# A change to a kernel

A Trainium2 kernel in raw Bass. Each change is traced through the code before it is run; then its result is given, and at the end why.

## The inputs

From the reference program:

~~~python
kernel_name = 'mk_adaln_d2_jaxref_r8_9b3cc8'
~~~

The reference program's inputs, by name, type and shape:

~~~text
L0_attn_x: float32 [4, 1024, 128]
L0_attn_Wq: float32 [128, 128]
L0_attn_Wk: float32 [128, 128]
L0_attn_Wv: float32 [256, 128]
L0_attn_Wg: float32 [256, 128]
L0_attn_Wo: float32 [128, 256]
L0_attn_gnorm_w: float32 [64]
L0_ffn_Wm: float32 [128, 128]
L0_ffn_bm: float32 [128]
L0_ffn_expert_emb: float32 [16, 16]
L0_ffn_W1: float32 [16, 16, 64]
L0_ffn_b1: float32 [16, 64]
L0_ffn_W2: float32 [16, 64, 16]
L0_ffn_b2: float32 [16, 16]
L0_ffn_Wo: float32 [128, 128]
L0_ffn_bo: float32 [128]
L0_c: float32 [4, 128]
L0_wmod: float32 [128, 768]
L1_attn_Q: float32 [64, 128, 16]
L1_attn_K: float32 [64, 128, 16]
L1_attn_V: float32 [64, 128, 16]
L1_attn_W: float32 [128, 64, 16]
L1_ffn_w_gate: float32 [352, 128]
L1_ffn_w_up: float32 [352, 128]
L1_ffn_w_down: float32 [128, 352]
L1_c: float32 [4, 128]
L1_wmod: float32 [128, 768]
~~~

## The kernel

This version passes the check below. Parts that the changes do not touch are left out, as marked.

~~~python
from contextlib import ExitStack
import concourse.bass as bass
from concourse import mybir
F32 = mybir.dt.float32
BF16 = mybir.dt.bfloat16
U32 = mybir.dt.uint32
ALU = mybir.AluOpType
ACT = mybir.ActivationFunctionType
AX_X = mybir.AxisListType.X
ds = bass.ds
B, T, D = 4, 1024, 128
P = 128
TB = T // P
NT = B * TB
GT = 4
GW = GT * P
NG = TB // GT
EPS = 1e-5
RH, RK, RV = 4, 32, 64
RVW = RH * RV
GH, HD, NE, NI = 8, 16, 16, 64
EP = NE // 2
HW = NE * HD // 2
X_PART = (0, 0, 1, 1, 0, 2)
W_PART = (0, 1, 0, 1, 2, 0)
KX = len(X_PART) * HD
KST = KX + 3
AH, AD = 16, 64
AP = AH // 2
FI = 352
FC = (128, 128, 96)
QB = 16
ROUND = 0.5 * 1.5 * 2.0 ** 23
BELOW_HALF = 1.0 - 2.0 ** -23
BIG = 1e30
ONE = 1
def columns(*items):
    at, where = 0, {}
    for name, width in items:
        where[name] = (at, width)
        at += width
    return where, at
CONSTS, CW = columns(("ident", P), ("chunk_decay", 1), ("gnorm", 1), ("causal", P), ("rank", NE), ("pick", 2 * 32),
                     ("b2", 2), ("bm", 1))
R_CONSTS, RCW = columns(("cos", T), ("sin", T), ("decay_mask", RH * P), ("q_decay", P), ("k_decay", P),
                        ("head_block", RVW))
def freed(base, k, ring):
    return base + max(k - ring + 1, 0)
def block_model_kernel(nc, io, out, stop=4):
    ctx = ExitStack()
    with ctx:
        def sem(name):
            return ctx.enter_context(nc.semaphore(name))
        def sems(prefix, names):
            return {n: sem(prefix + n) for n in names.split()}
        def sb(name, shape, dt=F32):
            return ctx.enter_context(nc.sbuf_tensor(name, shape, dt))
        banks = ctx.enter_context(nc.psum_tensor("banks", [P, 8, 512], F32))
# ... lines 59 to 68 left out
        eps = sb("eps", [P, TB])
        eps_sum = sb("eps_sum", [P, RH])
        ARENA = 43500
        arena = sb("arena", [P, ARENA])
        class Carver:
            def __init__(self, at=0):
                self.at = at
            def __call__(self, *dims, dt=F32):
# ... lines 77 to 89 left out
        def cst(name):
            at, width = CONSTS[name]
            return const[:, at:at + width]
        ident = cst("ident")
        ident16 = sb("ident16", [P, P], BF16)
        causal16 = sb("causal16", [P, P], BF16)
        carve = Carver()
        xn = carve(NG, GT, D)
        hT = carve(NG, GW)
        PHASE = carve.at
# ... lines 100 to 104 left out
        OVER = carve.at
# ... lines 106 to 138 left out
        carve3 = Carver(PHASE)
        w_qkv = carve3(3, D)
        w_z = carve3(AP, D)
        q_pair = carve3(T)
        k_pair = carve3(T)
        v_pair = carve3(TB, 2 * AD)
        probs = carve3(4, T)
        probsT = carve3(4, T)
        yT = carve3(AP, T)
        neg_max = carve3(2 * TB)
        denom = carve3(2 * TB)
        inv_den = carve3(2 * TB)
        carve4 = Carver(PHASE)
        FW = GT * FI
# ... lines 153 to 189 left out
        delta = carve(2, D)
        assert carve.at <= W1_AT, carve.at
        def rcst(name):
            at, width = R_CONSTS[name]
            return r_const[:, at:at + width]
        parts_dram = nc.dram_tensor("parts_dram", (2 * B, P, 3, GW), BF16).ap()
        wT_dram = nc.dram_tensor("wT_dram", (2 * B, P, GW), F32).ap()
        delta_g = sb("delta_g", [P, GT, D])
        loaded = sems("loaded_", "const mod x retention experts")
        setup = sems("setup_", "pool tanh twice silu wide mm evac cols abs sign rows wo")
# ... lines 200 to 210 left out
        a = sems("a_", "xn xnT hT w wz q k v q_sb k_sb v_sb s max exp inv norm pT even odd pv y z delta x bn mv")
# ... lines 212 to 217 left out
            def __init__(self, eng, chain_sem):
                self.eng, self.sem, self.base, self.k = eng, chain_sem, 0, 0
            def at(self, base):
                self.base, self.k = base, 0
            def link(self, ins):
                ins.then_inc(self.sem, 1)
                self.k += 1
                self.eng.wait_ge(self.sem, self.base + self.k)
        def bank(n):
            return banks[:, n, :]
        def apart(eng):
            eng.sem_inc(kept_apart, 1)
        def rstd_of_batch(pool, phase, b):
            n = phase * B + b
            cols = ds(b * TB, TB)
            pool.wait_ge(stats_ready, n + 1)
            apart(pool)
            pool.tensor_tensor(rstd[:, cols], meanvar[:, cols, 1], eps[:, :], ALU.add).then_inc(var_ready, 1)
            pool.wait_ge(var_ready, n + 1)
            apart(pool)
            pool.tensor_tensor(rstd[:, cols], rstd[:, cols], minus_half[:, :], ALU.pow).then_inc(rstd_ready, 1)
        def norm_group(dve, phase, sg, b, g):
            if g == 0:
                dve.wait_ge(rstd_ready, phase * B + b + 1)
            dve.wait_ge(sg["xnT"], ONE + freed(NG * b, g, NG))
            for k in range(GT):
                tile = b * TB + g * GT + k
                dve.tensor_scalar(xn[:, g, k, :], x[:, ds(tile, 1), :], meanvar[:, ds(tile, 1), 0],
                                  rstd[:, ds(tile, 1)], ALU.subtract, ALU.mult).then_inc(sg["xn"], 1)
        def transpose_group(pe, sg, b, g, to):
            for k in range(GT):
                pe.wait_ge(sg["xn"], ONE + TB * b + GT * g + k + 1)
                last = pe.transpose(bank(to)[:, k * P:(k + 1) * P], xn[:, g, k, :], ident)
            last.then_inc(sg["xnT"], 1)
        def modulate_group(act, sg, b, g, layer, shift, scale, frm):
            act.wait_ge(sg["xnT"], ONE + NG * b + g + 1)
            apart(act)
            act.activation(hT[:, g, :], bank(frm), ACT.Identity, scale=mod_cols[:, layer, scale, ds(b, 1)],
                           bias=mod_cols[:, layer, shift, ds(b, 1)]).then_inc(sg["hT"], 1)
        def keep_stats(dve, sg, b):
            dve.wait_ge(sg["mv"], ONE + TB * b + TB)
            apart(dve)
            dve.tensor_copy(meanvar[:, ds(TB * b, TB), :], tile_meanvar[:, :, :]).then_inc(stats_ready, 1)
        def update_tile(dve, sg, n, tile, gated, t):
            dve.wait_ge(sg["delta"], ONE + n + 1)
            dve.tensor_tensor(x[:, ds(tile, 1), :], x[:, ds(tile, 1), :], gated, ALU.add).then_inc(sg["x"], 1)
            dve.wait_ge(sg["x"], ONE + n + 1)
            apart(dve)
            dve.bn_stats(tile_stats[:, t, :], x[:, ds(tile, 1), :]).then_inc(sg["bn"], 1)
            dve.wait_ge(sg["bn"], ONE + n + 1)
            apart(dve)
            dve.bn_aggr(tile_meanvar[:, t, :], tile_stats[:, t, :]).then_inc(sg["mv"], 1)
        ROUTE_STEPS = 14
        def split(dve, to, rest, frm, done, base):
            chain = Chain(dve, done)
            chain.at(ONE + base)
            chain.link(dve.tensor_copy(to[:, 0, :], frm))
            chain.link(dve.tensor_tensor(rest, frm, to[:, 0, :], ALU.subtract))
            chain.link(dve.tensor_copy(to[:, 1, :], rest))
            chain.link(dve.tensor_tensor(to[:, 2, :], rest, to[:, 1, :], ALU.subtract))
        def route_group(dve, chain, b, g):
            def by(a):
                return a.rearrange("p (n e) -> p n e", e=NE)
            n = GT * GH
            R = {k: by(v[:, g, :]) for k, v in route.items()}
            m = {k: v[:, g, :] for k, v in small.items()}
            W = {k: v.unsqueeze(2).broadcast_to([P, n, NE]) for k, v in m.items()}
# ... lines 285 to 306 left out
        QUANT_STEPS = 9
        def quantise(dve, chain, to, frm, width):
            def by(v):
                return v.rearrange("p (n q) -> p n q", q=QB)
            def small(v):
                return v[:, 0:width // QB]
            def wide(v):
                return v[:, 0:width // QB].unsqueeze(2).broadcast_to([P, width // QB, QB])
# ... lines 315 to 324 left out
        def update_group(dve, sg, frm, n, b, g, layer, row, last=False):
            group = ds(TB * b + GT * g, GT)
            gates = mod_rows[:, ds(layer * B + b, 1), row, :].broadcast_to([P, GT, D])
            dve.tensor_tensor(delta_g[:, :, :], frm.rearrange("p (k d) -> p k d", k=GT), gates, ALU.mult).then_inc(sg["delta"], 1)
            dve.wait_ge(sg["delta"], ONE + n + 1)
            dve.tensor_tensor(x[:, group, :], x[:, group, :], delta_g[:, :, :], ALU.add).then_inc(sg["x"], 1)
            dve.wait_ge(sg["x"], ONE + n + 1)
            apart(dve)
            if last:
                return
            for k in range(GT):
                dve.bn_stats(tile_stats[:, GT * g + k, :], x[:, ds(TB * b + GT * g + k, 1), :]).then_inc(sg["bn"], 1)
            dve.wait_ge(sg["bn"], ONE + GT * n + GT)
            apart(dve)
            for k in range(GT):
                dve.bn_aggr(tile_meanvar[:, GT * g + k, :], tile_stats[:, GT * g + k, :]).then_inc(sg["mv"], 1)
            if g == NG - 1:
                keep_stats(dve, sg, b)
        PIECES_BEFORE = [sum(2 * (1 + k // GT) for k in range(i)) for i in range(TB + 1)]
        PIECES = PIECES_BEFORE[TB]
        def take_turned(eng, n, i, hh):
            done = a[("even", "odd")[hh]]
            for half in range(1 + i // GT):
                w = min(GW, (i + 1) * P - half * GW)
                eng.wait_ge(a["pT"], ONE + PIECES * n + PIECES_BEFORE[i] + 2 * half + hh + 1)
                if half == 0:
                    eng.wait_ge(a["pv"], ONE + freed(TB * n, i, 2))
                to = probsT[:, 2 * (i % 2) + hh, half * GW:half * GW + w]
                if hh == 0:
                    eng.tensor_copy(to, bank(4)[:, 0:w]).then_inc(done, 1)
                else:
                    eng.activation(to, bank(5)[:, 0:w], ACT.Copy).then_inc(done, 1)
        @block.sync
        def _(sp):
            sp.dma_start(const[:, :], io["const"]).then_inc(loaded["const"], 16)
            sp.dma_start(r_const, io["r_const"]).then_inc(loaded["const"], 16)
            sp.dma_start(cT, io["cT"]).then_inc(loaded["mod"], 16)
            sp.dma_start(wmod[:, 0, :], io["wmod0"]).then_inc(loaded["mod"], 16)
            sp.dma_start(wmod[:, 1, :], io["wmod1"]).then_inc(loaded["mod"], 16)
            for b in range(B):
                sp.dma_start(x[:, b * TB:(b + 1) * TB, :],
# ... lines 366 to 395 left out
                def widen(c2, c):
                    by_expert = wT_dram[ds(c, 1)].rearrange("o (n e) t -> e (o n) t", e=NE // 2)
                    for x8 in range(NE // 2):
                        sp.dma_start(w_wide[x8 * HD:(x8 + 1) * HD, c2, :, :],
                                     by_expert[x8:x8 + 1].broadcast_to([HD, 2 * GH, GW])).then_inc(e[f"wide{c2}"], 16)
# ... lines 401 to 409 left out
            if stop >= 3:
                sp.wait_ge(e["x"], ONE + NG * B)
                sp.dma_start(w_z, io["wz"]).then_inc(a["wz"], 16)
                with sp.Fori(0, B) as b:
                    with sp.Fori(0, AP) as p:
                        sp.wait_ge(a["v"], ONE + AP * b + p)
                        sp.dma_start(w_qkv, io["qkv"][ds(p, 1)].rearrange("o c n d -> (o c) n d")).then_inc(a["w"], 16)
            if stop >= 4:
                sp.wait_ge(f["zero"], ONE + 1)
                for n, name in enumerate(("w_gate", "w_up")):
                    full = 2 * P
                    sp.dma_start(w_raw[:, 3 * P * n:3 * P * n + full].rearrange("p (c k) -> p c k", c=2),
                                 io[name][0:full, :].rearrange("(c p) k -> p c k", p=P)).then_inc(f["w"], 16)
                    sp.dma_start(w_raw[0:FI - full, 3 * P * n + full:3 * P * (n + 1)], io[name][full:FI, :]).then_inc(f["w"], 16)
                sp.dma_start(w_raw[:, 6 * P:6 * P + FI], io["w_down"]).then_inc(f["w"], 16)
# ... lines 425 to 442 left out
        def _(pool):
# ... lines 444 to 446 left out
            pool.memset(eps[:, :], EPS).then_inc(setup["pool"], 1)
            pool.memset(eps_sum[:, :], EPS * RV).then_inc(setup["pool"], 1)
            pool.wait_ge(setup["pool"], 3)
# ... lines 450 to 488 left out
            if stop >= 3:
                with pool.Fori(0, B) as b:
                    rstd_of_batch(pool, 2, b)
                    with pool.Fori(0, AP) as p:
                        for i in range(TB):
                            for hh in range(2):
                                u = 2 * i + hh
                                n = (i + 1) * P
                                pool.wait_ge(a["inv"], ONE + 2 * TB * (AP * b + p) + u + 1)
                                row = probs[:, 2 * (i % 2) + hh, 0:n]
                                pool.tensor_tensor(row, row, inv_den[:, u:u + 1].broadcast_to([P, n]), ALU.mult).then_inc(a["norm"], 1)
            if stop >= 4:
                pool.wait_ge(a["x"], ONE + NG * B)
                pool.memset(w_raw, 0.0).then_inc(f["zero"], 1)
# ... lines 503 to 505 left out
        def _(act):
# ... lines 507 to 551 left out
            if stop >= 2:
# ... lines 553 to 569 left out
                with act.Fori(0, NG * B) as c:
# ... lines 571 to 577 left out
                    act.wait_ge(e["out"], ONE + c)
                    act.activation(combT, bank(6), ACT.Copy).then_inc(e["combT"], 1)
            if stop >= 3:
                with act.Fori(0, B) as b:
                    for g in range(NG):
                        modulate_group(act, a, b, g, 1, 0, 1, g)
                    with act.Fori(0, AP) as p:
                        n = AP * b + p
                        act.wait_ge(a["q"], ONE + n + 1)
                        act.activation(q_pair, banks[:, 0:2, :].rearrange("p n t -> p (n t)"), ACT.Copy, scale=1.0 / (2 * AD)).then_inc(a["q_sb"], 1)
                        act.wait_ge(a["v"], ONE + n + 1)
                        act.activation(v_pair.rearrange("p t v -> p (t v)"), banks[:, 4:6, :].rearrange("p n t -> p (n t)"), ACT.Copy).then_inc(a["v_sb"], 1)
                        for step in range(TB + 2):
                            if step < TB:
                                for hh in range(2):
                                    u = 2 * step + hh
                                    slot = 2 * (step % 2) + hh
                                    w = (step + 1) * P
                                    act.wait_ge(a["max"], ONE + 2 * TB * n + u + 1)
                                    act.wait_ge(a["pT"], ONE + PIECES * n + PIECES_BEFORE[max(step - 1, 0)])
                                    act.activation(probs[:, slot, 0:w], banks[:, 2 * hh:2 * hh + 2, :].rearrange("p n t -> p (n t)")[:, 0:w],
                                                   ACT.Exp, bias=neg_max[:, u:u + 1], accum_out=denom[:, u:u + 1]).then_inc(a["exp"], 1)
                            if 1 <= step <= TB:
                                take_turned(act, n, step - 1, 1)
                            if step in (GT + 1, TB + 1):
                                half = step // TB
                                act.wait_ge(a["pv"], ONE + TB * n + GT * half + GT)
                                if half == 0:
                                    act.wait_ge(a["z"], ONE + 2 * b)
                                apart(act)
                                act.activation(yT[:, ds(p, 1), half * GW:(half + 1) * GW].rearrange("p o t -> p (o t)"), bank(6 + half), ACT.Copy).then_inc(a["y"], 1)
            if stop >= 4:
                for n, (to, width) in enumerate(((gateT, 3 * P), (upT, 3 * P))):
                    act.wait_ge(f["wT"], ONE + n + 1)
                    act.activation(to, bank(n)[:, 0:width], ACT.Copy).then_inc(f["wT_sb"], 1)
                act.wait_ge(f["wT"], ONE + 3)
                act.activation(downT[:, 0:2, :], bank(2)[:, 0:2 * P].rearrange("p (c n) -> p c n", c=2), ACT.Copy).then_inc(f["wT_sb"], 1)
# ... lines 615 to 633 left out
        def _(pe):
# ... lines 635 to 743 left out
                def hidden_unit(cj, u):
                    pe.wait_ge(e["gelu"], ONE + 4 * cj + u + 1)
                    for n in range(2):
                        pair = 2 * u + n
                        last = pe.matmul(bank(2 * (u % 2) + n), w1_stack[0:KST, pair * P:(pair + 1) * P],
                                         stack_flat[0:KST, ds(cj, 1), :].rearrange("k o t -> k (o t)"), start=True, stop=True)
                    last.then_inc(e["hid"], 1)
                def outputs(cj, half):
                    pe.wait_ge(e["gelu"], ONE + 2 + 4 * cj + 2 * half + 2)
                    pe.wait_ge(e["z"], ONE + 2 * cj + half + 1)
                    for n in range(4):
                        last = pe.matmul(bank(4 + half)[32 * n:32 * n + 32, :], w2_pairs[:, 4 * half + n, :],
                                         hidden[:, 2 * half + n // 2, n % 2 * GW:(n % 2 + 1) * GW], start=True, stop=True)
                    last.then_inc(e["mm2"], 1)
                def head_group(cj, last=False):
                    for half in range(2):
                        if not (last and half):
                            for u in range(2):
                                hidden_unit(cj + half, (2 * (1 - half)) + u)
                        outputs(cj, half)
# ... lines 764 to 783 left out
                def chunk(c, c2, last=False):
                    with pe.Fori(0, GH - last) as j:
                        head_group(GH * c + j)
                    if last:
                        head_group(GH * c + GH - 1, last=True)
                    combine(c, c2)
# ... lines 790 to 794 left out
            if stop >= 3:
                pe.wait_ge(e["delta"], ONE + NG * B)
                pe.wait_ge(mask16, 2)
                with pe.Fori(0, B) as b:
                    for g in range(NG):
                        pe.wait_ge(a["delta"], ONE + NG * b)
                        transpose_group(pe, a, b, g, g)
                    with pe.Fori(0, AP) as p:
                        n = AP * b + p
                        pe.wait_ge(a["hT"], ONE + NG * b + NG)
                        pe.wait_ge(a["w"], ONE + 16 * n + 16)
                        pe.wait_ge(a["exp"], ONE + 2 * TB * n)
                        for m, done in enumerate(("q", "k")):
                            for g in range(NG):
                                last = pe.matmul(bank(2 * m + g), w_qkv[:, m, :], hT[:, g, :], start=True, stop=True)
                            last.then_inc(a[done], 1)
                        pe.wait_ge(a["even"], ONE + PIECES // 2 * n)
                        pe.wait_ge(a["odd"], ONE + PIECES // 2 * n)
                        for t in range(TB):
                            last = pe.matmul(bank(4 + t // GT)[:, t % GT * P:(t % GT + 1) * P], hT[:, t // GT, t % GT * P:(t % GT + 1) * P],
                                             w_qkv[:, 2, :], start=True, stop=True)
                        last.then_inc(a["v"], 1)
                        pe.wait_ge(a["q_sb"], ONE + n + 1)
                        pe.wait_ge(a["k_sb"], ONE + n + 1)
                        for step in range(TB + 2):
                            if step < TB:
                                i = step
                                for hh in range(2):
                                    head = slice(hh * AD, (hh + 1) * AD)
                                    if i:
                                        pe.wait_ge(a["exp"], ONE + 2 * TB * n + 2 * (i - 1) + hh + 1)
                                    for at in range(0, (i + 1) * P, GW):
                                        w = min(GW, (i + 1) * P - at)
                                        pe.matmul(bank(2 * hh + at // GW)[:, 0:w], q_pair[head, i * P:(i + 1) * P], k_pair[head, at:at + w],
                                                  start=True, stop=False, skip_group_check=True)
                                    diag = i * P % GW
                                    pe.matmul(bank(2 * hh + i // GT)[:, diag:diag + P], ident16[:, :], causal16[:, :], start=False, stop=True,
                                              skip_group_check=True).then_inc(a["s"], 1)
                            if 2 <= step:
                                i = step - 2
                                if i == 0:
                                    pe.wait_ge(a["v_sb"], ONE + n + 1)
                                if i % GT == 0:
                                    pe.wait_ge(a["y"], ONE + 2 * n)
                                pe.wait_ge(a["even"], ONE + PIECES // 2 * n + PIECES_BEFORE[i + 1] // 2)
                                pe.wait_ge(a["odd"], ONE + PIECES // 2 * n + PIECES_BEFORE[i + 1] // 2)
                                for kk in range(i + 1):
                                    for hh in range(2):
                                        last = pe.matmul(bank(6 + i // GT)[hh * AD:(hh + 1) * AD, i % GT * P:(i % GT + 1) * P],
                                                         v_pair[:, kk, hh * AD:(hh + 1) * AD], probsT[:, 2 * (i % 2) + hh, kk * P:(kk + 1) * P],
                                                         start=(kk == 0), stop=(kk == i), skip_group_check=True)
                                last.then_inc(a["pv"], 1)
                            if 1 <= step <= TB:
                                i = step - 1
                                for half in range(1 + i // GT):
                                    for hh in range(2):
                                        if half == 0:
                                            pe.wait_ge(a["norm"], ONE + 2 * TB * n + 2 * i + hh + 1)
                                        pe.wait_ge(a[("even", "odd")[hh]], ONE + PIECES // 2 * n + PIECES_BEFORE[i] // 2 + half)
                                        if i == 0:
                                            pe.wait_ge(a["v_sb"], ONE + n + 1)
                                        for kk in range(GT * half, min(GT * half + GT, i + 1)):
                                            last = pe.transpose(bank(4 + hh)[:, kk % GT * P:(kk % GT + 1) * P],
                                                                probs[:, 2 * (i % 2) + hh, kk * P:(kk + 1) * P], ident)
                                        last.then_inc(a["pT"], 1)
                    pe.wait_ge(a["wz"], ONE + 16)
                    pe.wait_ge(a["y"], ONE + 2 * AP * b + 2 * AP)
                    pe.wait_ge(a["exp"], ONE + 2 * TB * AP * b + 2 * TB * AP)
                    for t in range(TB):
                        for p in range(AP):
# ... lines 865 to 912 left out
        def _(dve):
# ... lines 914 to 1000 left out
                        dve.tensor_tensor(delta[:, t % 2, :], bank(0)[:, 0:D], mod_rows[:, ds(b, 1), 0, :].rearrange("p o d -> p (o d)"), ALU.mult).then_inc(r["delta"], 1)
# ... lines 1002 to 1031 left out
            if stop >= 3:
                dve.tensor_copy(ident16[:, :], ident).then_inc(mask16, 1)
                dve.tensor_copy(causal16[:, :], cst("causal")).then_inc(mask16, 1)
                with dve.Fori(0, B) as b:
                    for g in range(NG):
                        norm_group(dve, 2, a, b, g)
                    with dve.Fori(0, AP) as p:
                        n = AP * b + p
                        dve.wait_ge(a["k"], ONE + n + 1)
                        dve.tensor_copy(k_pair, banks[:, 2:4, :].rearrange("p n t -> p (n t)")).then_inc(a["k_sb"], 1)
                        for step in range(TB + 1):
                            if step < TB:
                                for hh in range(2):
                                    u = 2 * step + hh
                                    dve.wait_ge(a["s"], ONE + 2 * TB * n + u + 1)
                                    dve.wait_ge(a["exp"], ONE + 2 * TB * n)
                                    dve.tensor_reduce(neg_max[:, u:u + 1], banks[:, 2 * hh:2 * hh + 2, :].rearrange("p n t -> p (n t)")[:, 0:(step + 1) * P],
                                                      AX_X, ALU.max, negate=True).then_inc(a["max"], 1)
                            if step >= 1:
                                take_turned(dve, n, step - 1, 0)
                            if step < TB:
                                for hh in range(2):
                                    u = 2 * step + hh
                                    dve.wait_ge(a["exp"], ONE + 2 * TB * n + u + 1)
                                    dve.wait_ge(a["norm"], ONE + 2 * TB * n)
                                    dve.reciprocal(inv_den[:, u:u + 1], denom[:, u:u + 1]).then_inc(a["inv"], 1)
# ... lines 1058 to 1073 left out
                                              rstd[:, ds(tile, 1)], ALU.subtract, ALU.mult).then_inc(f["xn"], 1)
# ... lines 1075 to 1097 left out
def kernel(**inputs):
# ... lines 1099 to 1101 left out
    def f(name):
        return np.asarray(inputs[name])
    const, r_const = np.zeros((P, CW), np.float32), np.zeros((P, RCW), np.float32)
    def put(name, a):
        to, (at, width) = (const, CONSTS[name]) if name in CONSTS else (r_const, R_CONSTS[name])
        to[:a.shape[0], at:at + width] = a
    inv = (np.float32(1.0) / np.float32(10000.0) ** (np.arange(0, RK, 2, dtype=np.float32) / np.float32(RK))).astype(np.float32)
# ... lines 1109 to 1111 left out
    put("cos", np.tile(cos, (2 * RH, 1)))
    put("sin", np.tile(np.concatenate([-sin, sin]), (RH, 1)))
# ... lines 1114 to 1124 left out
    put("rank", np.tile(NE - np.arange(NE), (P, 1)))
# ... lines 1126 to 1131 left out
    def swapped(w):
        return w.reshape(RH, 2, RK // 2, D)[:, ::-1].reshape(RH * RK, D)
# ... lines 1134 to 1166 left out
    io = {}
    for name in arrays:
        a = np.ascontiguousarray(arrays[name])
        arrays[name] = a
        io[name] = nc.dram_tensor(f"in_{name}", a.shape, mybir.dt.from_np(a.dtype), kind="ExternalInput").ap()
    out = nc.dram_tensor("out_0", (B, T, D), F32, kind="ExternalOutput").ap()
# ... lines 1173 to 1176 left out
~~~

## The check

Each version is built for the chip and then run in the instruction-level simulator with its race detector on. The run must end, and the outputs must be finite and agree with the reference within bounds. A version can fail by a data race, a semaphore race, a deadlock, NaN or inf, wrong values, a read of memory that it has not written, or a refusal by the build. The simulator fills memory that was never written with NaN and refuses most reads of bytes that still belong to an earlier tile. The race detector takes semaphore waits and drains, with what follows from them, as order. Queue order serves between TensorE's matmuls and transposes, except in the row-tile case below; on another engine it does not order a compute instruction's write after an earlier compute instruction's read, whatever the distance. It also counts as data races, when nothing orders them, two engines on one PSUM bank and 32-partition quadrant, reads included; two matmuls from different row tiles of one tiling mode into one bank and quadrant; and two Pool instructions in which different Q7 cores both read or both write the same 16 partitions, the cores being counted from each operand's start partition. A wait on an engine's compute instruction covers its earlier compute instructions. Most reads of SBUF or PSUM bytes last written under another tensor's name are refused, padding included.

## Change 1, to the kernel above

~~~diff
--- before.py
+++ after.py
@@ -66,6 +66,7 @@
         meanvar = sb("meanvar", [P, NT, 2])
         rstd = sb("rstd", [P, NT])
         minus_half = sb("minus_half", [P, TB])
+        minus_one = sb("minus_one", [P, 1])
         eps = sb("eps", [P, TB])
         eps_sum = sb("eps_sum", [P, RH])
         ARENA = 43500
@@ -137,11 +138,11 @@
         g_abs = carve(2 * B, D)
         g_sign = carve(2 * B, D)
         carve3 = Carver(PHASE)
-        w_qkv = carve3(3, D)
+        w_qkv = carve3(2, 3, D)
         w_z = carve3(AP, D)
-        q_pair = carve3(T)
-        k_pair = carve3(T)
-        v_pair = carve3(TB, 2 * AD)
+        q_pair = carve3(2, T)
+        k_pair = carve3(2, T)
+        v_pair = carve3(2, TB, 2 * AD)
         probs = carve3(4, T)
         probsT = carve3(4, T)
         yT = carve3(AP, T)
@@ -208,7 +209,7 @@
         e = sems("e_", "xn xnT hT wm t logits l0 exp parts parts_out0 parts_out1 wT_out0 wT_out1 spread w wT wT_sbuf step ones "
                        "hid gelu mm2 z comb combT out delta x bn mv w1_parts w1_rows wide0 wide1")
         e_route = sem("e_route")
-        a = sems("a_", "xn xnT hT w wz q k v q_sb k_sb v_sb s max exp inv norm pT even odd pv y z delta x bn mv")
+        a = sems("a_", "xn xnT hT w0 w1 wz proj q_sb k_sb v_sb s max exp inv norm pT even odd pv y z delta x bn mv")
         f = sems("f_", "zero w xn rows rows_q rows_qT wq wT wT_sb x_sb up tanh gated hidden hidden_q hT h_sb out delta x")
         mask16 = sem("mask16")
         f_step = sem("f_step")
@@ -342,18 +343,35 @@
                 keep_stats(dve, sg, b)
         PIECES_BEFORE = [sum(2 * (1 + k // GT) for k in range(i)) for i in range(TB + 1)]
         PIECES = PIECES_BEFORE[TB]
-        def take_turned(eng, n, i, hh):
+        def take_turned(eng, n, i, hh, prev):
             done = a[("even", "odd")[hh]]
             for half in range(1 + i // GT):
                 w = min(GW, (i + 1) * P - half * GW)
                 eng.wait_ge(a["pT"], ONE + PIECES * n + PIECES_BEFORE[i] + 2 * half + hh + 1)
                 if half == 0:
-                    eng.wait_ge(a["pv"], ONE + freed(TB * n, i, 2))
+                    eng.wait_ge(a["pv"], ONE + TB * n + i - 1 + (i == 0 and not prev))
                 to = probsT[:, 2 * (i % 2) + hh, half * GW:half * GW + w]
                 if hh == 0:
                     eng.tensor_copy(to, bank(4)[:, 0:w]).then_inc(done, 1)
                 else:
                     eng.activation(to, bank(5)[:, 0:w], ACT.Copy).then_inc(done, 1)
+        PROJECTIONS = (("q", 0), ("k", 0), ("q", 1), ("k", 1), ("v", 0), ("v", 1))
+        TAKEN_BY_SCALAR = (0, 2, 4)
+        def take_projection(eng, n, parity, m, frm):
+            name, g = PROJECTIONS[m]
+            eng.wait_ge(a["proj"], ONE + len(PROJECTIONS) * n + m + 1)
+            to = {"q": q_pair[:, parity, g * GW:(g + 1) * GW], "k": k_pair[:, parity, g * GW:(g + 1) * GW],
+                  "v": v_pair[:, parity, g * GT:(g + 1) * GT, :].rearrange("p t v -> p (t v)")}[name]
+            if m in TAKEN_BY_SCALAR:
+                eng.activation(to, bank(frm), ACT.Copy, scale=1.0 / (2 * AD) if name == "q" else 1.0).then_inc(a[name + "_sb"], 1)
+            else:
+                eng.tensor_copy(to, bank(frm)).then_inc(a[name + "_sb"], 1)
+        def pairs_of_batch(eng, b, pair):
+            pair(AP * b, 0, 0, False, 0)
+            with eng.Fori(0, AP // 2 - 1) as i:
+                pair(AP * b + 2 * i + 1, 2 * i + 1, 1, True, i + 1)
+                pair(AP * b + 2 * i + 2, 2 * i + 2, 0, True, i + 1)
+            pair(AP * b + AP - 1, AP - 1, 1, True, None)
         @block.sync
         def _(sp):
             sp.dma_start(const[:, :], io["const"]).then_inc(loaded["const"], 16)
@@ -410,10 +428,18 @@
             if stop >= 3:
                 sp.wait_ge(e["x"], ONE + NG * B)
                 sp.dma_start(w_z, io["wz"]).then_inc(a["wz"], 16)
+                def load_pair(p, parity):
+                    sp.dma_start(w_qkv[:, parity, :, :], io["qkv"][ds(p, 1)].rearrange("o c n d -> (o c) n d")).then_inc(a[f"w{parity}"], 16)
+                for parity in range(2):
+                    load_pair(parity, parity)
                 with sp.Fori(0, B) as b:
-                    with sp.Fori(0, AP) as p:
-                        sp.wait_ge(a["v"], ONE + AP * b + p)
-                        sp.dma_start(w_qkv, io["qkv"][ds(p, 1)].rearrange("o c n d -> (o c) n d")).then_inc(a["w"], 16)
+                    with sp.Fori(0, AP // 2 - 1) as i:
+                        for parity in range(2):
+                            sp.wait_ge(a["proj"], ONE + len(PROJECTIONS) * (AP * b + 2 * i + parity + 1))
+                            load_pair(2 * i + parity + 2, parity)
+                    for parity in range(2):
+                        sp.wait_ge(a["proj"], ONE + len(PROJECTIONS) * (AP * b + AP - 2 + parity + 1))
+                        load_pair(parity, parity)
             if stop >= 4:
                 sp.wait_ge(f["zero"], ONE + 1)
                 for n, name in enumerate(("w_gate", "w_up")):
@@ -444,9 +470,10 @@
             for c in counters:
                 pool.sem_inc(c, ONE)
             pool.memset(minus_half[:, :], -0.5).then_inc(setup["pool"], 1)
+            pool.memset(minus_one[:, :], -1.0).then_inc(setup["pool"], 1)
             pool.memset(eps[:, :], EPS).then_inc(setup["pool"], 1)
             pool.memset(eps_sum[:, :], EPS * RV).then_inc(setup["pool"], 1)
-            pool.wait_ge(setup["pool"], 3)
+            pool.wait_ge(setup["pool"], 4)
             pool.wait_ge(loaded["const"], 32)
             pool.memset(q_block, 0.0).then_inc(r["qzero"], 1)
             with pool.Fori(0, B) as b:
@@ -494,11 +521,15 @@
                             for hh in range(2):
                                 u = 2 * i + hh
                                 n = (i + 1) * P
+                                pool.wait_ge(a["exp"], ONE + 2 * TB * (AP * b + p) + u + 1)
+                                row = probs[:, 2 * (i % 2) + hh, 0:n]
+                                pool.tensor_tensor(inv_den[:, u:u + 1], denom[:, u:u + 1], minus_one[:, :], ALU.pow).then_inc(a["inv"], 1)
                                 pool.wait_ge(a["inv"], ONE + 2 * TB * (AP * b + p) + u + 1)
-                                row = probs[:, 2 * (i % 2) + hh, 0:n]
                                 pool.tensor_tensor(row, row, inv_den[:, u:u + 1].broadcast_to([P, n]), ALU.mult).then_inc(a["norm"], 1)
             if stop >= 4:
                 pool.wait_ge(a["x"], ONE + NG * B)
+                for parity in range(2):
+                    pool.wait_ge(a[f"w{parity}"], ONE + 16 * (AP // 2 * B + 1))
                 pool.memset(w_raw, 0.0).then_inc(f["zero"], 1)
                 with pool.Fori(0, B) as b:
                     rstd_of_batch(pool, 3, b)
@@ -581,31 +612,40 @@
                 with act.Fori(0, B) as b:
                     for g in range(NG):
                         modulate_group(act, a, b, g, 1, 0, 1, g)
-                    with act.Fori(0, AP) as p:
-                        n = AP * b + p
-                        act.wait_ge(a["q"], ONE + n + 1)
-                        act.activation(q_pair, banks[:, 0:2, :].rearrange("p n t -> p (n t)"), ACT.Copy, scale=1.0 / (2 * AD)).then_inc(a["q_sb"], 1)
-                        act.wait_ge(a["v"], ONE + n + 1)
-                        act.activation(v_pair.rearrange("p t v -> p (t v)"), banks[:, 4:6, :].rearrange("p n t -> p (n t)"), ACT.Copy).then_inc(a["v_sb"], 1)
-                        for step in range(TB + 2):
-                            if step < TB:
-                                for hh in range(2):
-                                    u = 2 * step + hh
-                                    slot = 2 * (step % 2) + hh
-                                    w = (step + 1) * P
-                                    act.wait_ge(a["max"], ONE + 2 * TB * n + u + 1)
-                                    act.wait_ge(a["pT"], ONE + PIECES * n + PIECES_BEFORE[max(step - 1, 0)])
-                                    act.activation(probs[:, slot, 0:w], banks[:, 2 * hh:2 * hh + 2, :].rearrange("p n t -> p (n t)")[:, 0:w],
-                                                   ACT.Exp, bias=neg_max[:, u:u + 1], accum_out=denom[:, u:u + 1]).then_inc(a["exp"], 1)
-                            if 1 <= step <= TB:
-                                take_turned(act, n, step - 1, 1)
-                            if step in (GT + 1, TB + 1):
-                                half = step // TB
-                                act.wait_ge(a["pv"], ONE + TB * n + GT * half + GT)
-                                if half == 0:
-                                    act.wait_ge(a["z"], ONE + 2 * b)
-                                apart(act)
-                                act.activation(yT[:, ds(p, 1), half * GW:(half + 1) * GW].rearrange("p o t -> p (o t)"), bank(6 + half), ACT.Copy).then_inc(a["y"], 1)
+                    def take_y(n, p, half):
+                        act.wait_ge(a["pv"], ONE + TB * n + GT * half + GT)
+                        apart(act)
+                        act.activation(yT[:, ds(p, 1), half * GW:(half + 1) * GW].rearrange("p o t -> p (o t)"), bank(6 + half),
+                                       ACT.Copy).then_inc(a["y"], 1)
+                    def pair(n, p, parity, prev, next_turn):
+                        for step in range(TB):
+                            for hh in range(2):
+                                u = 2 * step + hh
+                                w = (step + 1) * P
+                                act.wait_ge(a["max"], ONE + 2 * TB * n + u + 1)
+                                turned = PIECES_BEFORE[step - 1] if step else (PIECES_BEFORE[TB - 1] - PIECES if prev else 0)
+                                act.wait_ge(a["pT"], ONE + PIECES * n + turned)
+                                act.activation(probs[:, 2 * (step % 2) + hh, 0:w], banks[:, 2 * hh:2 * hh + 2, :].rearrange("p n t -> p (n t)")[:, 0:w],
+                                               ACT.Exp, bias=neg_max[:, u:u + 1], accum_out=denom[:, u:u + 1]).then_inc(a["exp"], 1)
+                            if next_turn is not None and step == TB - 2:
+                                take_projection(act, n + 1, 1 - parity, 0, 6)
+                            if step:
+                                take_turned(act, n, step - 1, 1, prev)
+                            elif prev:
+                                take_turned(act, n - 1, TB - 1, 1, True)
+                            if prev and step == 1:
+                                take_y(n - 1, p - 1, 1)
+                            if step == GT + 1:
+                                take_y(n, p, 0)
+                            if next_turn is not None and step >= TB - 2:
+                                take_projection(act, n + 1, 1 - parity, 2 * (step - TB + 3), 6)
+                        if next_turn is None:
+                            take_turned(act, n, TB - 1, 1, True)
+                            take_y(n, p, 1)
+                    act.wait_ge(a["z"], ONE + 2 * b)
+                    for m in TAKEN_BY_SCALAR:
+                        take_projection(act, AP * b, 0, m, 2 + m)
+                    pairs_of_batch(act, b, pair)
             if stop >= 4:
                 for n, (to, width) in enumerate(((gateT, 3 * P), (upT, 3 * P))):
                     act.wait_ge(f["wT"], ONE + n + 1)
@@ -799,64 +839,91 @@
                     for g in range(NG):
                         pe.wait_ge(a["delta"], ONE + NG * b)
                         transpose_group(pe, a, b, g, g)
-                    with pe.Fori(0, AP) as p:
-                        n = AP * b + p
-                        pe.wait_ge(a["hT"], ONE + NG * b + NG)
-                        pe.wait_ge(a["w"], ONE + 16 * n + 16)
-                        pe.wait_ge(a["exp"], ONE + 2 * TB * n)
-                        for m, done in enumerate(("q", "k")):
-                            for g in range(NG):
-                                last = pe.matmul(bank(2 * m + g), w_qkv[:, m, :], hT[:, g, :], start=True, stop=True)
-                            last.then_inc(a[done], 1)
-                        pe.wait_ge(a["even"], ONE + PIECES // 2 * n)
-                        pe.wait_ge(a["odd"], ONE + PIECES // 2 * n)
-                        for t in range(TB):
-                            last = pe.matmul(bank(4 + t // GT)[:, t % GT * P:(t % GT + 1) * P], hT[:, t // GT, t % GT * P:(t % GT + 1) * P],
-                                             w_qkv[:, 2, :], start=True, stop=True)
-                        last.then_inc(a["v"], 1)
-                        pe.wait_ge(a["q_sb"], ONE + n + 1)
-                        pe.wait_ge(a["k_sb"], ONE + n + 1)
-                        for step in range(TB + 2):
-                            if step < TB:
-                                i = step
-                                for hh in range(2):
-                                    head = slice(hh * AD, (hh + 1) * AD)
-                                    if i:
-                                        pe.wait_ge(a["exp"], ONE + 2 * TB * n + 2 * (i - 1) + hh + 1)
-                                    for at in range(0, (i + 1) * P, GW):
-                                        w = min(GW, (i + 1) * P - at)
-                                        pe.matmul(bank(2 * hh + at // GW)[:, 0:w], q_pair[head, i * P:(i + 1) * P], k_pair[head, at:at + w],
-                                                  start=True, stop=False, skip_group_check=True)
-                                    diag = i * P % GW
-                                    pe.matmul(bank(2 * hh + i // GT)[:, diag:diag + P], ident16[:, :], causal16[:, :], start=False, stop=True,
-                                              skip_group_check=True).then_inc(a["s"], 1)
-                            if 2 <= step:
-                                i = step - 2
-                                if i == 0:
-                                    pe.wait_ge(a["v_sb"], ONE + n + 1)
-                                if i % GT == 0:
-                                    pe.wait_ge(a["y"], ONE + 2 * n)
-                                pe.wait_ge(a["even"], ONE + PIECES // 2 * n + PIECES_BEFORE[i + 1] // 2)
-                                pe.wait_ge(a["odd"], ONE + PIECES // 2 * n + PIECES_BEFORE[i + 1] // 2)
-                                for kk in range(i + 1):
-                                    for hh in range(2):
-                                        last = pe.matmul(bank(6 + i // GT)[hh * AD:(hh + 1) * AD, i % GT * P:(i % GT + 1) * P],
-                                                         v_pair[:, kk, hh * AD:(hh + 1) * AD], probsT[:, 2 * (i % 2) + hh, kk * P:(kk + 1) * P],
-                                                         start=(kk == 0), stop=(kk == i), skip_group_check=True)
-                                last.then_inc(a["pv"], 1)
-                            if 1 <= step <= TB:
-                                i = step - 1
-                                for half in range(1 + i // GT):
-                                    for hh in range(2):
-                                        if half == 0:
-                                            pe.wait_ge(a["norm"], ONE + 2 * TB * n + 2 * i + hh + 1)
-                                        pe.wait_ge(a[("even", "odd")[hh]], ONE + PIECES // 2 * n + PIECES_BEFORE[i] // 2 + half)
-                                        if i == 0:
-                                            pe.wait_ge(a["v_sb"], ONE + n + 1)
-                                        for kk in range(GT * half, min(GT * half + GT, i + 1)):
-                                            last = pe.transpose(bank(4 + hh)[:, kk % GT * P:(kk % GT + 1) * P],
-                                                                probs[:, 2 * (i % 2) + hh, kk * P:(kk + 1) * P], ident)
-                                        last.then_inc(a["pT"], 1)
+                    def project(n, turn, parity, m, to):
+                        name, g = PROJECTIONS[m]
+                        if m == 0:
+                            pe.wait_ge(a[f"w{parity}"], ONE + 16 * turn + 16)
+                        which = "qkv".index(name)
+                        if name != "v":
+                            last = pe.matmul(bank(to), w_qkv[:, parity, which, :], hT[:, g, :], start=True, stop=True)
+                        else:
+                            for k in range(GT):
+                                last = pe.matmul(bank(to)[:, k * P:(k + 1) * P], hT[:, g, k * P:(k + 1) * P], w_qkv[:, parity, which, :],
+                                                 start=True, stop=True)
+                        last.then_inc(a["proj"], 1)
+                    def project_next(n, turn, parity, m):
+                        if m == 0:
+                            pe.wait_ge(a["y"], ONE + 2 * (n - 1) + 1)
+                        else:
+                            name, g = PROJECTIONS[m - 1]
+                            pe.wait_ge(a[name + "_sb"], ONE + 2 * n + g + 1)
+                        project(n, turn, parity, m, 6)
+                    def scores_of(n, parity, i, prev):
+                        if i % GT == 0:
+                            pe.wait_ge(a["q_sb"], ONE + 2 * n + i // GT + 1)
+                            pe.wait_ge(a["k_sb"], ONE + 2 * n + i // GT + 1)
+                        for hh in range(2):
+                            head = slice(hh * AD, (hh + 1) * AD)
+                            if i or prev:
+                                pe.wait_ge(a["exp"], ONE + 2 * TB * n + 2 * (i - 1) + hh + 1)
+                            for at in range(0, (i + 1) * P, GW):
+                                w = min(GW, (i + 1) * P - at)
+                                pe.matmul(bank(2 * hh + at // GW)[:, 0:w], q_pair[head, parity, i * P:(i + 1) * P], k_pair[head, parity, at:at + w],
+                                          start=True, stop=False, skip_group_check=True)
+                            diag = i * P % GW
+                            pe.matmul(bank(2 * hh + i // GT)[:, diag:diag + P], ident16[:, :], causal16[:, :], start=False, stop=True,
+                                      skip_group_check=True).then_inc(a["s"], 1)
+                    def values_of(n, parity, i):
+                        if i == 0:
+                            pe.wait_ge(a["v_sb"], ONE + 2 * n + 2)
+                        if i == GT:
+                            pe.wait_ge(a["y"], ONE + 2 * n)
+                        pe.wait_ge(a["even"], ONE + PIECES // 2 * n + PIECES_BEFORE[i + 1] // 2)
+                        pe.wait_ge(a["odd"], ONE + PIECES // 2 * n + PIECES_BEFORE[i + 1] // 2)
+                        for kk in range(i + 1):
+                            for hh in range(2):
+                                last = pe.matmul(bank(6 + i // GT)[hh * AD:(hh + 1) * AD, i % GT * P:(i % GT + 1) * P],
+                                                 v_pair[:, parity, kk, hh * AD:(hh + 1) * AD], probsT[:, 2 * (i % 2) + hh, kk * P:(kk + 1) * P],
+                                                 start=(kk == 0), stop=(kk == i), skip_group_check=True)
+                        last.then_inc(a["pv"], 1)
+                    def turn_probs(n, i):
+                        for half in range(1 + i // GT):
+                            for hh in range(2):
+                                if half == 0:
+                                    pe.wait_ge(a["norm"], ONE + 2 * TB * n + 2 * i + hh + 1)
+                                pe.wait_ge(a[("even", "odd")[hh]], ONE + PIECES // 2 * n + PIECES_BEFORE[i] // 2 + half)
+                                for kk in range(GT * half, min(GT * half + GT, i + 1)):
+                                    last = pe.transpose(bank(4 + hh)[:, kk % GT * P:(kk % GT + 1) * P],
+                                                        probs[:, 2 * (i % 2) + hh, kk * P:(kk + 1) * P], ident)
+                                last.then_inc(a["pT"], 1)
+                    def pair(n, p, parity, prev, next_turn):
+                        for step in range(TB):
+                            def next_piece(slot):
+                                if next_turn is not None and step >= TB - 2:
+                                    project_next(n + 1, AP // 2 * b + next_turn, 1 - parity, 3 * (step - TB + 2) + slot)
+                            scores_of(n, parity, step, prev)
+                            next_piece(0)
+                            if step >= 2:
+                                values_of(n, parity, step - 2)
+                            elif prev:
+                                values_of(n - 1, 1 - parity, TB - 2 + step)
+                            next_piece(1)
+                            if step >= 1:
+                                if step == 1 and not prev:
+                                    pe.wait_ge(a["q_sb"], ONE + 2 * n + 2)
+                                    pe.wait_ge(a["k_sb"], ONE + 2 * n + 2)
+                                turn_probs(n, step - 1)
+                            elif prev:
+                                turn_probs(n - 1, TB - 1)
+                            next_piece(2)
+                        if next_turn is None:
+                            values_of(n, parity, TB - 2)
+                            turn_probs(n, TB - 1)
+                            values_of(n, parity, TB - 1)
+                    pe.wait_ge(a["hT"], ONE + NG * b + NG)
+                    for m in range(len(PROJECTIONS)):
+                        project(AP * b, AP // 2 * b, 0, m, 2 + m)
+                    pairs_of_batch(pe, b, pair)
                     pe.wait_ge(a["wz"], ONE + 16)
                     pe.wait_ge(a["y"], ONE + 2 * AP * b + 2 * AP)
                     pe.wait_ge(a["exp"], ONE + 2 * TB * AP * b + 2 * TB * AP)
@@ -1035,26 +1102,27 @@
                 with dve.Fori(0, B) as b:
                     for g in range(NG):
                         norm_group(dve, 2, a, b, g)
-                    with dve.Fori(0, AP) as p:
-                        n = AP * b + p
-                        dve.wait_ge(a["k"], ONE + n + 1)
-                        dve.tensor_copy(k_pair, banks[:, 2:4, :].rearrange("p n t -> p (n t)")).then_inc(a["k_sb"], 1)
-                        for step in range(TB + 1):
-                            if step < TB:
-                                for hh in range(2):
-                                    u = 2 * step + hh
-                                    dve.wait_ge(a["s"], ONE + 2 * TB * n + u + 1)
-                                    dve.wait_ge(a["exp"], ONE + 2 * TB * n)
-                                    dve.tensor_reduce(neg_max[:, u:u + 1], banks[:, 2 * hh:2 * hh + 2, :].rearrange("p n t -> p (n t)")[:, 0:(step + 1) * P],
-                                                      AX_X, ALU.max, negate=True).then_inc(a["max"], 1)
-                            if step >= 1:
-                                take_turned(dve, n, step - 1, 0)
-                            if step < TB:
-                                for hh in range(2):
-                                    u = 2 * step + hh
-                                    dve.wait_ge(a["exp"], ONE + 2 * TB * n + u + 1)
-                                    dve.wait_ge(a["norm"], ONE + 2 * TB * n)
-                                    dve.reciprocal(inv_den[:, u:u + 1], denom[:, u:u + 1]).then_inc(a["inv"], 1)
+                    def pair(n, p, parity, prev, next_turn):
+                        for step in range(TB):
+                            for hh in range(2):
+                                u = 2 * step + hh
+                                dve.wait_ge(a["s"], ONE + 2 * TB * n + u + 1)
+                                dve.tensor_reduce(neg_max[:, u:u + 1], banks[:, 2 * hh:2 * hh + 2, :].rearrange("p n t -> p (n t)")[:, 0:(step + 1) * P],
+                                                  AX_X, ALU.max, negate=True).then_inc(a["max"], 1)
+                            if next_turn is not None and step >= TB - 2:
+                                take_projection(dve, n + 1, 1 - parity, 2 * (step - TB + 2) + 1, 6)
+                            if step:
+                                take_turned(dve, n, step - 1, 0, prev)
+                            elif prev:
+                                take_turned(dve, n - 1, TB - 1, 0, True)
+                        if next_turn is not None:
+                            take_projection(dve, n + 1, 1 - parity, 5, 6)
+                        else:
+                            take_turned(dve, n, TB - 1, 0, True)
+                    for m in range(len(PROJECTIONS)):
+                        if m not in TAKEN_BY_SCALAR:
+                            take_projection(dve, AP * b, 0, m, 2 + m)
+                    pairs_of_batch(dve, b, pair)
                     for g in range(NG):
                         dve.wait_ge(a["z"], ONE + NG * b + g + 1)
                         update_group(dve, a, bank(g), NG * b + g, b, g, 1, 0)
~~~

### Trace

1. Hunks in order.
 - `minus_one` [P,1] is added.
 - `carve3` doubles `w_qkv`, `q_pair`, `k_pair` and `v_pair` by parity.
 - Semaphores `w q k v` become `w0 w1 proj`.
 - `take_turned` gets a new `pv` count. `PROJECTIONS`, `take_projection` and `pairs_of_batch` are new.
 - SP prefetches weights per parity.
 - Pool sets `minus_one`, takes over the reciprocal as `pow`, and waits for the last loads before `memset(w_raw)`.
 - ACT, PE and DVE are rewritten as a pipeline. A batch's first pair is projected into banks 2 to 7, and later pairs through bank 6. Tile 7 of a pair is finished inside the next pair.

2. Constants: TB=8, AP=8, GT=4, NG=2, PIECES_BEFORE = 0,2,4,6,8,12,16,20,24, PIECES=24. Space: `carve3` ends near 2048+768+1024+3·2048+2·4096+8192+48 = 26416 floats, against 43500 in the arena. `minus_one` adds 4 bytes. Space closes.

3. Weight turns. Do the pair, parity and load counts agree? `pairs_of_batch` runs pair 0, then i=0..2 gives pairs 1..6, then pair 7. Pair 0 has `next_turn` 0 and projects pair 1 at parity 1, waiting for w1 at 16·4b+16. At i=0, pair 1 projects pair 2 at parity 0, turn 4b+1. At i=2, pair 6 projects pair 7 at parity 1, turn 4b+3. SP loads each parity once up front, three times in the inner loop and once at the batch end, so turn 4b+4 is the next batch's first. Each reload waits `proj` ≥ 6·(finished pairs), so all reads of that parity are over. In total 17 loads per parity; Pool waits 16·(4·4+1)=272. The counts agree, and the unused last loads are ordered before `memset(w_raw)`.

4. First pair of a batch, PSUM. Projection m goes to bank 2+m. For b≥1, PE has waited for every `y` and `exp` of the old batch, and `hT` follows. For b=0, PE waits `e["delta"]`, and `hT` puts the ACT work before it in the past. Scores at step 0 write banks 0 and 2. Bank 2 held q0, and `q_sb` ≥ 2n+1 closes it. Bank 3, first written by scores at step 4, held k0, whose `k_sb` was waited at step 0. Banks 4 and 5 held q1 and k1; `if step == 1 and not prev` waits both at 2n+2 before `turn_probs`. Banks 6 and 7 held v0 and v1; `values_of(…,0)` waits `v_sb` ≥ 2n+2.

5. Bank 6 in the tail of a middle pair n. Does the first projection overwrite y? `project_next` with m=0 is called with n+1, hence `y` ≥ 2n+1. The order of y is half 1 of n-1 (2n), then half 0 of n (2n+1), which ACT takes at step 5. So bank 6 is free. Each later m waits for the previous evacuation: q0, k0, q1, k1, v0 in turn. The next pair's `values_of` i=0 waits for both v halves. At steps 0 and 1 the late values of tiles 6 and 7 go to bank 7. Tile 4 then waits `y` ≥ 2n, so bank 7 was taken. No conflict.

6. `v_sb` is raised by ACT (v0) and DVE (v1). Can the wrong one meet a wait? In the steady state v1 is not projected until `v_sb` ≥ 2n+1 is met, so only v0 can meet it. In a first pair nobody waits at 2n+1; only 2n+2 is used, which needs both. `q_sb` belongs to ACT alone, `k_sb` to DVE alone.

7. Deadlock, steps 6 and 7. PE: scores6, m0, values4, m1, turn5, m2; then scores7, m3, values5, m4, turn6, m5. ACT: exp6, take m0, turned5, m2; exp7, turned6, m4. DVE: max6, m1, turned5; max7, m3, turned6, m5. m1 needs ACT's m0, which precedes turned5. m2 needs DVE's m1, which precedes turned5 too. turn5 needs the norm of tile 5 only. m3 needs ACT's m2; m4 needs DVE's m3; m5 needs ACT's m4, whose predecessor turned6 needs turn6, issued before m5. Everything moves.

8. Boundary, steps 0 and 1 of the next pair. PE: scores0, values6 of n-1, turn7 of n-1; scores1, values7 of n-1, turn0 of n. ACT exp0 waits pT = 24n+20-24, which is tile 6 of n-1, already issued. ACT and DVE then take tile 7. exp1 waits 24n, satisfied by turn7. values7 needs even and odd of tile 7, taken at step 0. ACT's turned0 waits turn0; y half 1 waits values7. No cycle. In the last pair, values6, turn7 and values7 match ACT's and DVE's trailing `take_turned` and `take_y`.

9. `probs` and `probsT` slots. exp at step s waits tiles up to s-2 turned; at step 0 with `prev` that is tile 6, the slot 0 owner, and at step 1 all 24 pieces. `take_turned` waits pv = 8n+i-1. At i=0 with `prev`, 8n-1 covers tile 6; at i=1, 8n covers tile 7; at i=0 without `prev` the boolean makes it 8n. Both rings close.

10. `inv_den` moves to Pool, and the DVE wait on `norm` goes. May the next pair's `pow` overwrite `inv_den[u]` before the old multiply has read it? Queue order does not serve. The `pow` waits `exp` of (n+1,u); exp0 waits pT of tile 6 of n, and those transposes waited `norm` for u up to 13. From step 1 on, all of pair n is covered, u=14,15 included. The same chain protects `denom` from ACT's next accumulator write. Between `pow` and the multiply stands the wait on `inv`.

11. `pow` with exponent -1 on a positive sum gives the reciprocal. All operands are SBUF, starting at partition 0, so each Q7 core has its own partitions. `minus_one` is written before `setup["pool"]` ≥ 4, and four memsets raise it.

12. `neg_max`: DVE's wait for `exp` ≥ 16n has gone. DVE waits `s`, and `scores_of` at i=0 with `prev` waits exp 16n-1 and 16n, so old reads of u=0 and 1 are past; later u follow. With `prev` false, PE's end-of-batch `exp` wait precedes.

13. Operand parities. `q_pair` at 1-parity was last read by pair n-1's scores and `v_pair` by values7 at step 1 of pair n. Both precede, on PE, the projection that `proj` reports; the Trainium skill's PSUM page says MATMULs start and complete in program order. Scores for i<4 use only the first half of q and k; at i=4 the second half is waited for. `yT`: ACT's `z` wait, moved ahead of the batch, keeps the old batch's readers apart.

14. Left out: the formation of `counters`, phase 4 layout and z matmuls. The diff renames within `sems("a_")`, and Pool's extra wait covers the phase boundary. Nothing visible contradicts it.

15. Weighing: no fault was found. The riskiest new access is the bank 6 projection beside `y` and `values_of`. It is closed by `pe.wait_ge(a["y"], ONE + 2 * (n - 1) + 1)` and the `_sb` waits. What remains is unseen phase layout and the two-engine `v_sb`. The forecast is a pass.

Verdict before the run: it passes the check (chance of passing: 85 in 100).

### Result

The version passed the check.

## Why change 1 passed

A near version failed with a data race:

~~~text
RaceCondition: Single-core race (core 0)
WRITE(arena) without proper synchronization with prior op WRITE(arena) that updates a_w0 to 273, but this WRITE only waited on a_w0 >= 257. The prior op is SDMA packets on HWDGE queue of SP (qSPDynamicHW) engines 0,1,2,3,4,5,6,7,8,9,10,11,12,13,14,15 (#189 on engine 0).
Prior Instruction I-408 :  SP DMACopy wait:S[a_proj]>=R[SP_tmp_405] out=[dt.float32@arena_set+2048:[[43500, 128], [1, 384]]] in=[dt.float32@in_qkv_set:[[384, 128], [1, 384]]] queue=qSPDynamicHW mode=Copy oob_is_err=True cce_op=AluOpType.bypass single_packet=False ant_dge_precooked=True  update:S[a_w0]+=16
[cut]
~~~

From that version to this one:

~~~diff
--- before.py
+++ after.py
@@ -441,6 +441,4 @@
                         sp.wait_ge(a["proj"], ONE + len(PROJECTIONS) * (AP * b + AP - 2 + parity + 1))
                         load_pair(parity, parity)
-                for parity in range(2):
-                    sp.wait_ge(a[f"w{parity}"], ONE + 16 * (AP // 2 * B + 1))
             if stop >= 4:
                 sp.wait_ge(f["zero"], ONE + 1)
@@ -531,4 +529,6 @@
             if stop >= 4:
                 pool.wait_ge(a["x"], ONE + NG * B)
+                for parity in range(2):
+                    pool.wait_ge(a[f"w{parity}"], ONE + 16 * (AP // 2 * B + 1))
                 pool.memset(w_raw, 0.0).then_inc(f["zero"], 1)
                 with pool.Fori(0, B) as b:
~~~

At the end of each batch, `load_pair(parity, parity)` loads the next batch's first weights. After the last batch nothing reads that load, so no projection or `a["x"]` count proves that it has landed. Each parity gets 1 + 4·(3+1) = 17 loads, so with `ONE` the counter ends at 1 + 16·17 = 273. PE's last weight wait, turn 15, asks only 1 + 16·16 = 257.

Pool then runs `pool.memset(w_raw, 0.0)`. `w_raw`'s carving is not printed, but the message shows two writes of `arena` that overlap. I-408 writes at 2048, which is `PHASE` and the first word of parity 0 of `w_qkv`. It carries `a_w0` to 273, and the later write had waited only for 257. The cut message does not name that later write; it is likely the memset.

The near version had the wait `ONE + 16 * (AP // 2 * B + 1)` on SP, before SP's own `f["zero"]` wait. That orders SP's later loads but not Pool's memset. This version puts the same wait, 273, on Pool directly before the memset, for both parities.

The rule, from the check and the skill's DMA page, is that a DMA's data has landed once its full completion count has arrived and been waited for.

On a chip. No chip run of this version is shown, and a pass in the simulator leaves that open.

The trace in hindsight. Step 3 decided it: 17 loads per parity, 272 above `ONE`, and the unused last loads ordered before `memset(w_raw)`. Step 15 nevertheless ranked bank 6 as the riskiest access; the near run points to the memset.

Step 7 is false in "turn5 needs the norm of tile 5 only". `turn_probs` also waits for `even` and `odd`, at `ONE` + 12n + 6 for half 0 and 12n + 7 for half 1. The second needs tile 5's half 0 taken; ACT and DVE take it after m0 and m1, both issued before turn5, so no cycle arises.

Step 14 rested on left-out lines. The message settles that the two phases overlap in `arena` at these bytes; the pass settles the remaining doubts for the simulator only.

To carry over. When a change prefetches weights past the last use, count the loads that no compute consumes, and check that the engine that next writes those bytes itself waits for the final count, or for something that follows from it.
